# A change to a kernel

A Trainium2 kernel in Tile. Each change is traced through the code before it is run; then its result is given, and at the end why.

## The inputs

From the reference program:

~~~python
kernel_name = 'mk_decoder_preln_d2_seqx_r8_a07fb5'
~~~

The reference program's inputs, by name, type and shape:

~~~text
x: float32 [1, 1024, 128]
ctx_768: float32 [1, 6404, 96]
L0_attn_w_q: float32 [128, 128]
L0_attn_w_k: float32 [128, 128]
L0_attn_w_v: float32 [128, 128]
L0_attn_w_o: float32 [128, 128]
L0_xattn_wq: float32 [128, 128]
L0_xattn_bq: float32 [128]
L0_xattn_wk: float32 [96, 128]
L0_xattn_bk: float32 [128]
L0_xattn_wv: float32 [96, 128]
L0_xattn_bv: float32 [128]
L0_xattn_wo: float32 [128, 128]
L0_xattn_bo: float32 [128]
L0_ffn_rw1: float32 [128, 512]
L0_ffn_rb1: float32 [512]
L0_ffn_rw2: float32 [512, 8]
L0_ffn_rb2: float32 [8]
L0_ffn_W1: float32 [8, 128, 512]
L0_ffn_b1: float32 [8, 512]
L0_ffn_W2: float32 [8, 512, 128]
L0_ffn_b2: float32 [8, 128]
L1_attn_Wq: float32 [128, 128]
L1_attn_bq: float32 [128]
L1_attn_Wdown: float32 [128, 32]
L1_attn_bdown: float32 [32]
L1_attn_Wup: float32 [32, 256]
L1_attn_bup: float32 [256]
L1_attn_Wout: float32 [128, 128]
L1_attn_bout: float32 [128]
L1_xattn_w_q: float32 [128, 1024]
L1_xattn_w_kv: float32 [96, 2048]
L1_xattn_w_out: float32 [1024, 128]
L1_xattn_b_out: float32 [128]
L1_ffn_Wg: float32 [128, 8]
L1_ffn_bg: float32 [8]
L1_ffn_W1: float32 [8, 128, 512]
L1_ffn_W2: float32 [8, 512, 128]
L1_ffn_W3: float32 [8, 128, 512]
~~~

## The kernel

This version passes the check below. Parts that the changes do not touch are left out, as marked.

~~~python
from collections import deque
from contextlib import ExitStack
import numpy as np
import concourse.bass as bass
import concourse.tile as tile
from concourse import mybir
from concourse.masks import make_identity
FP = mybir.dt.float32
FPR = mybir.dt.float32r
BF = mybir.dt.bfloat16
I32 = mybir.dt.int32
AF = mybir.ActivationFunctionType
ALU = mybir.AluOpType
AX = mybir.AxisListType
PSUM = bass.MemoryType.PSUM
DRAM = bass.MemoryType.DRAM
T = 1024
TH = 512
E = 128
H = 16
HP = 8
DH = 8
SK = 6404
NKT = 51
CTX = 96
NE = 8
FF = 512
NC = FF // 128
EPS = 1e-5
D_LO = 1e-26
# ... lines 31 to 36 stand in the diff
    return min(128, s - 128 * j)
class Task:
    def __init__(self, gen):
        self.gen, self.done = gen, False
    def step(self):
        if not self.done:
            try:
                next(self.gen)
            except StopIteration:
                self.done = True
    def finish(self):
        while not self.done:
            self.step()
class Parts:
    def __init__(self, t):
        self.t, self.at = t, 0
    def tile(self, shape, dtype, name):
        n = int(np.prod(shape[1:]))
        a = self.t[0:shape[0], self.at:self.at + n]
        self.at += n
        d = " ".join(f"d{i}" for i in range(len(shape) - 1))
        return a.rearrange(f"p ({d}) -> p {d}", **{f"d{i}": v for i, v in enumerate(shape[1:])}) if len(shape) > 2 else a
class Decoder:
    def __init__(self, tc, io, out, exact_max, flags=None):
        self.tc, self.nc, self.io, self.out = tc, tc.nc, io, out
# ... lines 62 to 64 left out
        self.pre = "g_" if exact_max else "f_"
        self.tasks = deque()
    def pool(self, ctx, name, bufs=1, **kw):
        if "space" not in kw:
            kw["reuse_waits"] = "tile"
        return ctx.enter_context(self.tc.tile_pool(name=self.pre + name, bufs=bufs, **kw))
    def mm(self, out, lhsT, rhs, start=True, stop=True, **kw):
        self.nc.tensor.matmul(out=out, lhsT=lhsT, rhs=rhs, start=start, stop=stop, **kw)
    def sc(self, name="sc"):
        return self.ps.tile([128, 2, 512], FP, name=name, tag="sc")
    def bank(self, name="acc"):
        return self.pa.tile([128, 512], FP, name=name, tag="acc")
    def wk(self, i, name, dtype=FP):
        return self.wkp.tile([128, TH], dtype, name=name, tag=f"s{i}")
    def spawn(self, gen):
        t = Task(gen)
        self.tasks.append(t)
        return t
    def tick(self, n=1):
        for _ in range(n):
            while self.tasks and self.tasks[0].done:
                self.tasks.popleft()
            if self.tasks:
                self.tasks[0].step()
    def need(self, *tasks):
        for t in tasks:
            t.finish()
    def run(self):
        with ExitStack() as ctx:
            self.setup(ctx)
            with ExitStack() as cr:
                with ExitStack() as cb:
                    self.open_l0(cb)
                    with ExitStack() as cq:
                        self.open_a0(cq)
                        pre = [Task(self.a0_pre(h)) for h in range(2)]
                        kv0 = [Task(self.k0_steps()), Task(self.v0_steps())]
                        pre[0].step()
                        self.init_l0()
                        self.need(pre[0])
                        self.load_ops(self.a0, 0, TH, 0)
                        for _ in range(8):
                            kv0[0].step()
                        self.need(pre[1])
                        self.load_ops(self.a0, 0, TH, 4)
                        self.tasks.extend(kv0)
                        self.attend8(0, TH, True, self.a0, tick=1, lag=2,
                                     ahead=lambda: self.load_ops(self.a0, 1, T, 0))
                        self.need(kv0[0])
                        pre = Task(self.chain(self.tail8(0, self.a0), self.x0_pre(0)))
                        self.tasks.appendleft(pre)
                        self.attend8(1, T, True, self.a0, lag=2,
                                     ahead=lambda: (self.need(pre), self.load_ops(self.x0, 0, SK, 0)))
                        self.need(*kv0)
                    pre = self.spawn(self.chain(self.tail8(1, self.a0), self.x0_pre(1)))
                    self.attend8(0, SK, False, self.x0,
                                 ahead=lambda: self.load_ops(self.x0, 1, SK, 0))
                    self.need(pre)
                    self.open_ffn0(cr)
                    pre = self.spawn(self.chain(self.tail8(0, self.x0), self.norm_steps(0), self.router0(0)))
                    self.attend8(1, SK, False, self.x0)
                    self.need(pre)
                ca = ctx.enter_context(ExitStack())
# ... lines 128 to 149 stand in the diff
    def pause(self, n):
        for _ in range(n):
            yield
    def store(self, h):
        self.nc.sync.dma_start(
            out=self.out.rearrange("o (t p) d -> p (o t) d", p=128)[:, 4 * h:4 * h + 4, :], in_=self.x[h])
    def setup(self, ctx):
        nc = self.nc
        c = self.const = self.pool(ctx, "const")
        self.xp = self.pool(ctx, "xres", bufs=2)
        self.pp = self.pool(ctx, "p", bufs=6)
        self.lnp = self.pool(ctx, "ln", bufs=1)
        self.wkp = self.pool(ctx, "wk", bufs=1)
        self.ps = self.pool(ctx, "ps", bufs=3, space=PSUM)
        self.pa = self.pool(ctx, "acc", bufs=2, space=PSUM)
        self.x = [None, None]
        self.xT = [None, None]
        self.xn = [None, None]
        xin = self.io["x"].rearrange("o (t p) d -> p (o t) d", p=128)
        for h in range(2):
            self.x[h] = self.xp.tile([128, 4, E], FP, name="x", tag=f"x{h}")
# ... lines 171 to 175 left out
        self.onesb = c.tile([128, 128], BF, name="onesb")
        nc.vector.memset(self.onesb, 1.0)
# ... lines 178 to 211 left out
    def norm_steps(self, h):
# ... lines 213 to 218 left out
        xn = self.lnp.tile([128, 4, E], FP, name="ln_xn", tag=f"xn{h}")
        xT = self.lnp.tile([128, TH], FP, name="ln_xT", tag=f"xT{h}")
# ... lines 221 to 231 left out
        tp = self.sc("tp")
# ... lines 233 to 235 left out
        self.xn[h], self.xT[h] = xn, xT
# ... lines 237 to 253 left out
    def head_norms(self, src, n, dst):
        sq = self.wkp.tile([128, TH], BF, name="sq", tag="sq")
# ... lines 256 to 272 left out
    def q_steps(self, L, h, qT, kmx):
        nc = self.nc
        q6 = self.wkp.tile([128, 6, TH], BF, name="q6", tag="q6")
# ... lines 276 to 289 left out
    def open_l0(self, ctx):
        nc, io = self.nc, self.io
        sp = self.pool(ctx, "l0")
        kp = self.pool(ctx, "l0_k")
        t2 = self.pool(ctx, "l0_t2", bufs=2)
        dp = self.pool(ctx, "l0_d", space=DRAM)
        self.ctxT = kp.tile([CTX + 1, SK], FP, name="ctxT")
# ... lines 297 to 325 left out
        self.a0["V"] = [sp.tile([128, 4 * VW + 24], FP, name=f"va{h}") for h in range(2)]
        self.V0 = sp.tile([128, NKT * VW + 24], FP, name="V0")
    def open_a0(self, ctx):
        qp = self.pool(ctx, "a0_q")
        self.a0["Q"] = [qp.tile([128, 4, 2, TH], BF, name=f"qb{i}") for i in range(2)]
    def init_l0(self):
        nc = self.nc
        for n, Q in ((0, self.a0["Q"][0]), (1, self.a0["Q"][1]), (2, self.x0["Q"][0]), (3, self.x0["Q"][1])):
            Q = Q if n < 2 else Q.unsqueeze(1)
# ... lines 335 to 340 left out
        for V in (*self.a0["V"], self.V0):
# ... lines 342 to 347 left out
    def a0_pre(self, h):
        nc, L = self.nc, self.a0
        yield from self.norm_steps(h)
        xT, w = self.xT[h], L["w"]
        pj = self.sc("pj")
# ... lines 353 to 360 left out
        if not self.exact:
            sq = L["t2"].tile([128, 2, TH], BF, name="ksq", tag="ksq", bufs=1)
# ... lines 363 to 384 left out
        pv = self.sc("pv")
# ... lines 386 to 389 left out
    def k0_steps(self):
# ... lines 391 to 393 left out
        for c in range(nch):
            n = min(T, SK - T * c)
            sl = slice(T * c, T * c + n)
            pj = self.sc("pk").rearrange("p a b -> p (a b)")
# ... lines 398 to 405 left out
            if not self.exact:
                sq = L["t2"].tile([128, T], BF, name="ksq", tag="ksq", bufs=1)
# ... lines 408 to 424 left out
    def v0_steps(self):
        nc, w = self.nc, self.kvw
        vv = self.v_view(self.V0)[:, :, :, 0:DH]
        for j0 in range(0, NKT, 4):
            pv = self.sc("pv")
# ... lines 430 to 443 left out
    def x0_pre(self, h):
        nc, L = self.nc, self.x0
        yield from self.norm_steps(h)
        pj = self.sc("pj")
# ... lines 448 to 461 left out
        for hh in range(2):
# ... lines 463 to 483 left out
    def attend8(self, h, s, causal, L, tick=1, lag=1, ahead=None):
        nc = self.nc
        nk = (s + 127) // 128
# ... lines 487 to 493 left out
        accs, P = {}, {}
# ... lines 495 to 501 left out
        def scores(i):
            p, js = groups[i]
            Kt, Qt = fetch(p)
            if self.exact and js[0] == 0:
                self.max_rows8(h, s, causal, Kt, Qt)
            for j in js:
                kw, off = ktile(j, s), offset(j)
                sc = self.sc()
                diag = causal and 128 * j >= TH * h
                for hh in range(2):
                    self.mm(sc[0:kw, hh, off:TH], Kt[:, 128 * j:128 * j + kw], Qt[:, hh, off:TH], stop=not diag)
                    if diag:
                        w = 128 * j - TH * h - off
                        self.mm(sc[:, hh, off:off + w + 128], self.identb, self.tri[:, 128 - w:256],
                                start=False, stop=True)
                t = P[(i, j)] = self.pp.tile([128, 2, TH], FP, name="P", tag="P")
                nc.scalar.activation(t[0:kw, :, off:TH], sc[0:kw, :, off:TH], AF.Exp, scale=ISQ8)
        def pv(i):
            p, js = groups[i]
            if p not in accs:
                accs[p] = self.bank()
            a = accs[p]
            for hh in range(2):
                for j in js:
                    kw = ktile(j, s)
                    off = offset(j)
                    g = 32 * (2 * hh + j % 2)
                    c = 9 * (2 * p + hh)
                    V, o = Vt(j)
                    self.mm(a[g:g + 32, off:TH], V[0:kw, o + c:o + c + 32], P[(i, j)][0:kw, hh, off:TH],
                            start=j < 2, stop=j == lastj[j % 2])
            for j in js:
                del P[(i, j)]
            if i % npg == npg - 1:
                ae = L["t2"].tile([128, TH], FP, name="ae", tag="ae")
                nc.vector.tensor_copy(ae, a)
                nc.sync.dma_start(out=L["od"][h][p].rearrange("g r n -> (g r) n"), in_=ae)
# ... lines 539 to 547 left out
    def tail8(self, h, L):
# ... lines 549 to 555 left out
        base = self.x[h]
        if L["bo"] is not None:
            base = self.wk(4, "xb").rearrange("p (t d) -> p t d", d=E)
# ... lines 559 to 569 left out
        xn = self.xp.tile([128, 4, E], FP, name="x", tag=f"x{h}")
# ... lines 571 to 586 left out
        for hh in range(2):
# ... lines 588 to 618 left out
        tp = self.sc("nmp")
# ... lines 620 to 626 left out
    def gates(self, pool, lg, bias, tri):
        nc = self.nc
        sh = [128, 4, NE, NE]
# ... lines 630 to 653 left out
        g = pool.tile(s3, FP, name="gate")
        nc.vector.tensor_tensor(g, ex, rd.unsqueeze(2).broadcast_to(s3), ALU.mult)
        return g
    def tri_mask(self, pool):
# ... lines 658 to 660 left out
        nc.gpsimd.affine_select(out=t, in_=t, pattern=[[1, NE], [-1, NE]], compare_op=ALU.is_gt, fill=0.0,
                                base=0, channel_multiplier=0)
        return t
    def gate_T(self, pool, g):
# ... lines 665 to 667 left out
        gT = pool.tile([NE, TH], FP, name="gateT")
        self.nc.vector.tensor_copy(gT, gp[0:NE, 0, :])
        return gT
    def mm3(self, out, w, x, start=True, stop=True):
        self.mm(out, w[0], x[0], start=start, stop=False)
        self.mm(out, w[0], x[1], start=False, stop=False)
        self.mm(out, w[1], x[0], start=False, stop=stop)
# ... lines 675 to 687 left out
        d = dpool.tile([NE, TH], FP, name="gd", tag="gd")
        self.nc.sync.dma_start(out=d, in_=gT)
        return d
    def untranspose(self, yT, base, dst):
        tp = self.sc("ut")
        for t in range(4):
            self.nc.tensor.transpose(tp[:, 0, 128 * t:128 * t + 128], yT[:, 128 * t:128 * t + 128], self.ident)
        self.nc.vector.tensor_tensor(dst, tp[:, 0, :].rearrange("p (t d) -> p t d", d=E), base, ALU.add)
    def open_ffn0(self, ctx):
        io = self.io
        kw = dict(side="right")
        wp = self.pool(ctx, "f0_w", **kw)
        F = self.f0 = dict(we=self.pool(ctx, "f0_we", bufs=3, **kw), e={}, s={}, gate={})
# ... lines 701 to 712 left out
        F = self.f0
# ... lines 714 to 716 left out
    def load0(self, i):
        F = self.f0
        if i >= 2 * NE or (i >= NE and i < NE + F["nb"]) or i in F["e"]:
            return
        e = F["order"][i][1]
        t = F["e"][i] = F["we"].tile([128, 2, FF], FP, name="we", tag="we")
        self.nc.sync.dma_start(out=t[:, 0, :], in_=self.io["f0_W1"][e])
        self.nc.sync.dma_start(out=t[:, 1, :].rearrange("p (c d) -> p c d", d=E),
                               in_=self.io["f0_W2"][e].rearrange("(c p) d -> p c d", p=128))
    def expert0(self, i):
        F = self.f0
        if i >= 2 * NE:
            return
        e = F["order"][i][1]
        if i < NE or i >= NE + F["nb"]:
            if i not in F["s"]:
                self.load0(i)
                F["s"][i] = F["s"][e, "last"] = self.split_w(F["sp"], F["e"].pop(i), i < 2)
            return F["s"][i]
        return F["s"][e, "last"]
    def router0(self, hf):
        nc, F = self.nc, self.f0
        xT, bb = self.xT[hf], F["bb"]
        hr = []
        for c in range(0, NC, 2):
            pj = self.sc("h")
            for i in range(2):
                self.mm(pj[:, i, :], F["rw1"][:, 128 * (c + i):128 * (c + i) + 128], xT)
            for i in range(2):
                h = self.wk(c + i, "hr")
                nc.scalar.activation(h, pj[:, i, :], AF.Relu, bias=bb[:, c + i:c + i + 1])
                hr.append(h)
            yield
        yield from self.pause(2)
        lg = self.sc("lg")[:, 0, 0:4 * NE].rearrange("p (t e) -> p t e", e=NE)
        for t in range(4):
            for c in range(NC):
                self.mm(lg[:, t, :], hr[c][:, 128 * t:128 * t + 128], F["rw2"][:, c, :], start=c == 0, stop=c == NC - 1)
        tp = Parts(self.wkp.tile([128, 3 * TH], FP, name="g", tag="q6"))
        g = self.gates(tp, lg, F["rb2"], F["tri"])
        yield from self.pause(3)
# ... lines 758 to 827 stand in the diff
        A = self.a1 = dict(wp=wp)
        A["tp"] = self.pool(ctx, "a1_t", bufs=1)
        A["bp"] = self.pool(ctx, "a1_b", bufs=1)
        A["lp"] = self.pool(ctx, "a1_l")
        for nme, shp in (("a1_wq", [128, 256]), ("a1_bq", [1, 256]), ("a1_wd", [128, 32]), ("a1_wu", [33, 384]),
                         ("a1_bd", [32, 1]), ("a1_rope", [128, 8, 2, DH]), ("a1_wo", [128, E])):
            A[nme] = self.load(wp, nme, shp)
        A["bo"] = self.bcast_row(wp, io["a1_bo"], E, "a1_bo")
    def attn1(self, hf):
        nc, A = self.nc, self.a1
        tp, bp = A["tp"], A["bp"]
        yield from self.norm_steps(hf)
        xT = self.xT[hf]
        base = A["lp"].tile([128, 4, E], FP, name="xb")
        nc.gpsimd.tensor_tensor(base, self.x[hf], A["bo"].unsqueeze(1).broadcast_to([128, 4, E]), ALU.add)
        lat = A["lp"].tile([33, TH], FP, name="lat")
        nc.gpsimd.memset(lat[32:33, :], 1.0)
        pj = self.sc("pj")
        self.mm(pj[0:32, 0, :], A["a1_wd"], xT)
        nc.vector.tensor_scalar(lat[0:32, :], pj[0:32, 0, :], A["a1_bd"], None, ALU.add)
        xn = self.xp.tile([128, 4, E], FP, name="x", tag=f"x{hf}")
# ... lines 849 to 852 left out
        def project(t):
            ts = slice(128 * t, 128 * t + 128)
            pj = self.sc("pj")
# ... lines 856 to 868 left out
        def probs(t):
            qk = qks.pop(t)
            s = tp.tile([128, H, H], FP, name="s")
            for i in (1, 0):
                hs = slice(8 * i, 8 * i + 8)
# ... lines 874 to 889 left out
        def mix(t):
# ... lines 891 to 893 left out
            for i in range(2):
                hs = slice(8 * i, 8 * i + 8)
                pv = bp.tile(hd, FP, name="pv", tag="pr", bufs=2)
# ... lines 897 to 906 left out
            for i in range(2):
                nc.vector.tensor_reduce(o[:, 8 * i:8 * i + 8], pvs[i], AX.X, ALU.add)
                yield
            nc.vector.tensor_tensor(o, o, rd.unsqueeze(2).broadcast_to([128, H, DH]), ALU.mult)
            yield
        def out(t):
            po = self.sc("po")
            nc.tensor.transpose(po[:, 0, 0:128], os.pop(t).rearrange("p h d -> p (h d)"), self.ident)
# ... lines 915 to 917 left out
            self.mm(po[:, 1, 0:E], oT, A["a1_wo"])
            nc.vector.tensor_tensor(xn[:, t, :], base[:, t, :], po[:, 1, 0:E], ALU.add)
# ... lines 920 to 927 left out
                yield from out(t - 1)
            yield from mix(t)
        yield from out(3)
        self.x[hf] = xn
        yield from self.norm_steps(hf)
# ... lines 933 to 955 stand in the diff
        def weights(p):
            t = W[p] = wp.tile([128, 4, 128], FP, name="w", tag="w")
            nc.sync.dma_start(out=t, in_=io["x1_w"][p])
# ... lines 959 to 973 stand in the diff
            kt = K[(p, c)] = kp.tile([128, 2, 512], FPR, name="kt", tag="kt")
            for hh in range(2):
                a = slice(64 * hh, 64 * hh + 64)
                b = slice(64 - 64 * hh, 128 - 64 * hh)
                nc.scalar.copy(kt[a, hh, 0:w], pk[a, 0:w])
                nc.vector.tensor_tensor(kt[b, hh, 0:w], pk[a, 0:w], kt[a, hh, 0:w].bitcast(FP), ALU.subtract)
# ... lines 980 to 986 stand in the diff
                pn = ps[:, 1, :]
                for i in range(n):
# ... lines 989 to 1000 stand in the diff
                self.mm(pv[0:kw, i, :], cx[:, 128 * i:128 * i + kw], W[p][0:CTX, 1, :])
                n += kw == 128
            if n:
                nc.vector.tensor_copy(vt[:, 0:n, :], pv[:, 0:n, :])
            if kw < 128:
                nc.vector.tensor_copy(vt[0:kw, n, :], pv[0:kw, n, :])
        def query(p, hh, hf):
            pq = self.sc("pq")[:, 0, :]
            for r in range(2):
                self.mm(pq[64 * r:64 * r + 64, :], W[p][:, 2, 64 * hh:64 * hh + 64], self.xT[hf])
            qp = X[f"q{p % 2}"]
            hi = qp.tile([128, TH], FPR, name="qhi", tag=f"hi{hh}{hf}")
            lo = qp.tile([128, TH], FPR, name="qlo", tag=f"lo{hh}{hf}")
            nc.scalar.copy(hi, pq)
            nc.vector.tensor_tensor(lo, pq, hi.bitcast(FP), ALU.subtract)
            Q[(p, hh, hf)] = (hi, lo)
            if self.exact:
                return
            if hh == 0:
                qn[(p, hf)] = sm.tile([128, TH], BF, name="qsq", tag=f"qsq{hf}", bufs=1)
            a = slice(64 * hh, 64 * hh + 64)
            nc.scalar.activation(qn[(p, hf)][a, :], pq[a, :], AF.Square)
        def bound(p, hfs):
            b = sm.tile([128, 2], FP, name="bias", tag=f"bias{hfs[0]}")
            for hf in hfs:
                bias[(p, hf)] = b
# ... lines 1027 to 1030 left out
            for i, hf in enumerate(hfs):
                self.mm(pn[32 * i:32 * i + 32, 0, :], self.half2, qn[(p, hf)])
            n = 32 * len(hfs)
            n2 = sm.tile([128, 2], FP, name="n2", tag="n2")
# ... lines 1035 to 1039 left out
                nc.tensor.transpose(tp[:, i, :], n2[:, i:i + 1], self.ident)
            mx = sm.tile([1, 2, 32], FP, name="mx", tag="mx")
            nc.vector.tensor_reduce(mx, tp.rearrange("o a (g r) -> o a r g", g=4), AX.X, ALU.max)
            pr = sm.tile([1, 2], FP, name="pr", tag="pr")
            nc.vector.tensor_tensor(pr, mx[:, 0, 0:2], mx[:, 1, 0:2], ALU.mult)
            nc.gpsimd.tensor_tensor(pr, pr, self.half[0:1, :].broadcast_to([1, 2]), ALU.pow)
# ... lines 1046 to 1052 stand in the diff
                hi, lo = Q[(p, hh, hf)]
                m = sm.tile([128, 4], FP, name="xm", tag="xm")
                for t in range(4):
                    mc = sm.tile([128, 16], FP, name="xmc", tag="xmc")
                    for c in range(NCH):
                        w = min(512, SK - 512 * c)
                        sc = self.sc("sx")[:, 0, :]
                        for i, qq in enumerate((hi, lo)):
                            self.mm(sc[:, 0:w], qq[:, 128 * t:128 * t + 128], K[(p, c)][:, hh, 0:w],
                                    start=i == 0, stop=i == 1)
                        nc.vector.tensor_reduce(mc[:, c:c + 1], sc[:, 0:w], AX.X, ALU.max)
                    nc.vector.tensor_reduce(m[:, t:t + 1], mc[:, 0:NCH], AX.X, ALU.max)
                self.neg_rows(sm, X["dp"], m, [t3[i:i + 1, :] for i in range(3)])
        def scores(p, j, hfs):
            c, i = j // 4, j % 4
            kw = ktile(j, SK)
# ... lines 1069 to 1086 stand in the diff
            for hf in hfs:
                if j == 0:
# ... lines 1089 to 1106 stand in the diff
            for hh in range(2):
                self.mm(ps[64 * hh:64 * hh + 64, 0, :], self.ones[:, 0:64], den[hh][:, hf, :])
            rd = self.wk(2 + hf, "rd")
            nc.vector.reciprocal(rd, ps[:, 0, :])
            nc.vector.tensor_tensor(ae, ae, rd, ALU.mult)
            yield
            yield
            for t in range(4):
                self.mm(ps[:, 1, 128 * t:128 * t + 128], ae[:, 128 * t:128 * t + 128], W[p][:, 3, :])
# ... lines 1116 to 1155 stand in the diff
                    if j == 11 + (11 * c) // 4:
                        key_chunk(p + 1, c)
                for hf in range(2):
# ... lines 1159 to 1173 stand in the diff
        F = self.f1 = dict(we=self.pool(ctx, "f1_we", bufs=2), e={}, s={})
        F["dp"] = self.pool(ctx, "f1_d", bufs=2, space=DRAM)
        F["wg"] = self.load(wp, "f1_Wg", [128, NE])
        F["bg"] = self.bcast_row(wp, io["f1_bg"], NE, "f1_bg")
        F["tri"] = self.tri_mask(wp)
        F["order"] = [(0, e) for e in range(NE)] + [(1, (e + NE - 4) % NE) for e in range(NE)]
        F["nb"] = 4
        for i in range(2):
            self.load1(i)
    def open_ffn1_rest(self, ctx):
        F = self.f1
        kw = dict(side="right")
        F["sp"] = self.pool(ctx, "f1_s", bufs=F["nb"], **kw)
        F["hp"] = self.pool(ctx, "f1_h", bufs=2, **kw)
        F["tp"] = self.pool(ctx, "f1_t", bufs=2, **kw)
    def load1(self, i):
        F = self.f1
        if i >= 2 * NE or (i >= NE and i < NE + F["nb"]) or i in F["e"]:
            return
        e = F["order"][i][1]
        t = F["e"][i] = F["we"].tile([128, 3, FF], FP, name="we", tag="we")
        self.nc.sync.dma_start(out=t[:, 0, :], in_=self.io["f1_W1"][e])
        self.nc.sync.dma_start(out=t[:, 1, :], in_=self.io["f1_W3"][e])
        self.nc.sync.dma_start(out=t[:, 2, :].rearrange("p (c d) -> p c d", d=E),
                               in_=self.io["f1_W2"][e].rearrange("(c p) d -> p c d", p=128))
    def expert1(self, i):
        F = self.f1
        if i >= 2 * NE:
            return
        e = F["order"][i][1]
        if i < NE or i >= NE + F["nb"]:
            if i not in F["s"]:
                self.load1(i)
# ... lines 1207 to 1213 stand in the diff
        order = [e for h, e in F["order"] if h == hf]
        base = tp.tile([128, 4, E], FP, name="xb")
        nc.gpsimd.tensor_tensor(base, self.x[hf], xtok, ALU.add)
        lg = self.bank("lg")[:, 0:4 * NE].rearrange("p (t e) -> p t e", e=NE)
        for t in range(4):
            self.mm(lg[:, t, :], xT[:, 128 * t:128 * t + 128], F["wg"])
        self.expert1(i0)
        g = self.gates(tp, lg, F["bg"], F["tri"])
        gT = self.gate_T(tp, g)
        gd = self.gate_rows(F["dp"], gT)
        y = self.bank("y")
        X = {}
        def inputs(i):
            if i >= NE:
                return
            G = tp.tile([128, TH], FP, name="G", tag="G", bufs=2)
            e = order[i]
            nc.sync.dma_start(out=G, in_=gd[e:e + 1, :].broadcast_to([128, TH]))
            x = self.wk(6 + i % 2, "xg")
            nc.vector.tensor_tensor(x, xT, G, ALU.mult)
            xs = X[i] = [tp.tile([128, TH], FPR, name=f"xs{k}", tag=f"xs{k}") for k in range(2)]
            nc.scalar.copy(xs[0], x)
            nc.vector.tensor_tensor(xs[1], x, xs[0].bitcast(FP), ALU.subtract)
        def hidden(i):
            w = self.expert1(i0 + i)
            xs = X.pop(i)
            out = []
            for c in range(0, NC, 2):
                ab = []
                for k in range(2):
                    ps = self.sc("ab")
                    for m in range(2):
                        s = slice(128 * (c + m), 128 * (c + m) + 128)
                        self.mm3(ps[:, m, :], [v[:, k, s] for v in w], xs)
                    ab.append(ps)
                sg = self.pp.tile([128, 2, TH], FP, name="sg", tag="P")
                nc.scalar.activation(sg, ab[0], AF.Silu)
                h = self.pp.tile([128, 2, TH], FP, name="h", tag="P")
                nc.vector.tensor_tensor(h, sg, ab[1], ALU.mult)
                hh, hl = (hp.tile([128, 2, TH], FPR, name=n, tag=f"{n}{c}") for n in ("hh", "hl"))
                nc.scalar.copy(hh, h)
                nc.vector.tensor_tensor(hl, h, hh.bitcast(FP), ALU.subtract)
                out += [(hh[:, m, :], hl[:, m, :]) for m in range(2)]
            return out
        inputs(0)
        inputs(1)
        self.expert1(i0 + 1)
        hs = {0: hidden(0)}
        for i in range(NE):
            self.load1(i0 + i + 3)
            self.expert1(i0 + i + 2)
            inputs(i + 2)
            if i + 1 < NE:
                hs[i + 1] = hidden(i + 1)
            h = hs.pop(i)
            w = [s[:, 2, :].rearrange("p (c d) -> p c d", d=E) for s in self.expert1(i0 + i)]
            for c in range(NC):
                self.mm3(y, [v[:, c, :] for v in w], h[c], start=i == 0 and c == 0,
                         stop=i == NE - 1 and c == NC - 1)
        yT = tp.tile([128, TH], FP, name="yT")
        nc.scalar.copy(yT, y)
# ... lines 1275 to 1280 stand in the diff
    d = {}
    d["x"] = a["x"]
    d["ctxT"] = c(np.concatenate([a["ctx_768"][0].T, np.ones((1, SK), a["x"].dtype)]))
    d["a0_w"] = c(np.stack([a["L0_attn_w_q"].T, a["L0_attn_w_k"].T, a["L0_attn_w_v"].T,
                           a["L0_attn_w_o"].T], axis=1))
# ... lines 1286 to 1291 left out
    d["f0_rw2"] = c(a["L0_ffn_rw2"].reshape(4, 128, NE).transpose(1, 0, 2))
    d["f0_b1"] = c(np.concatenate([a["L0_ffn_rb1"].reshape(4, 128).T,
                                   a["L0_ffn_b1"].reshape(NE * 4, 128).T], axis=1))
# ... lines 1295 to 1300 left out
    wk, bk = up[:, :, 0].reshape(32, 128), bu[:, 0].reshape(128)
# ... lines 1302 to 1305 left out
    d["a1_wu"] = c(np.concatenate([np.concatenate([wk, wk[:, perm], up[:, :, 1].reshape(32, 128)], axis=1),
# ... lines 1307 to 1328 left out
def decoder_kernel(tc, io, out):
    nc = tc.nc
    with ExitStack() as ctx:
# ... lines 1332 to 1335 left out
        with tc.tile_pool(name="flag_ps", bufs=1, space=PSUM) as pp:
# ... lines 1337 to 1349 left out
def kernel(**inputs):
# ... lines 1351 to 1354 left out
    io = {n: nc.dram_tensor(f"in_{n}", a.shape, mybir.dt.from_np(a.dtype), kind="ExternalInput").ap()
# ... lines 1356 to 1362 left out
~~~

## The check

Each version is built for the chip and then run in the instruction-level simulator with its race detector on. The run must end, and the outputs must be finite and agree with the reference within bounds. A version can fail by a data race, a semaphore race, a deadlock, NaN or inf, wrong values, a read of memory that it has not written, or a refusal by the build. The simulator fills memory that was never written with NaN and refuses most reads of bytes that still belong to an earlier tile. Tile gives a tile its slot at its first write; tiles of one tag take their slots in the order in which the code first writes them, while other ready work may be reordered; a deadlock over slots is found when the kernel is built.

## Change 1, to the kernel above

~~~diff
--- before.py
+++ after.py
@@ -31,6 +31,8 @@
 D_HI = 1e30
 VW = 9 * H
 NFLAG = 32
+LAG_FIRST = 22
+LAG_LAST = 12
 ISQ8 = float(1.0 / np.sqrt(np.float32(8.0)))
 NEG = -3.0e38
 def ktile(j, s):
@@ -128,22 +130,13 @@
                 self.open_attn1(ca)
                 self.open_ffn0_rest(cr)
                 pre = self.spawn(self.chain(self.tail8(1, self.x0), self.norm_steps(1), self.router0(1)))
-                self.ffn0(0, 1)
-                self.need(pre)
-                pre = self.spawn(self.attn1(0))
-                self.ffn0(1, 2)
-                self.need(pre)
+                rest = self.ffn0(pre)
             with ExitStack() as cr:
                 self.open_x1(cr)
-                pre = self.spawn(self.attn1(1))
-                self.xattn1(ctx, ca, pre)
+                self.xattn1(ctx, ca, rest)
             with ExitStack() as cr:
                 self.open_ffn1_rest(cr)
-                for h in range(2):
-                    self.need(Task(self.norm_steps(h)))
-                for h in range(2):
-                    self.ffn1(h)
-                    self.store(h)
+                self.ffn1()
     def chain(self, *gens):
         for g in gens:
             yield from g
@@ -758,70 +751,80 @@
         gT = self.gate_T(tp, g)
         F["gate"][hf] = gT, self.gate_rows(F["dp"], gT)
         yield
-    def ffn0(self, hf, rate):
+    def ffn0(self, pre):
         nc, F = self.nc, self.f0
-        xT, bb, tp, hp = self.xT[hf], F["bb"], F["tp"], F["hp"]
-        i0 = NE * hf
-        order = [e for h, e in F["order"] if h == hf]
-        self.expert0(i0)
-        xs = [tp.tile([128, TH], FPR, name=f"xs{i}", tag=f"xs{i}") for i in range(2)]
-        nc.scalar.copy(xs[0], xT)
-        nc.vector.tensor_tensor(xs[1], xT, xs[0].bitcast(FP), ALU.subtract)
-        def hidden(i):
-            w = [s[:, 0, :] for s in self.expert0(i0 + i)]
-            bcol = NC + NC * order[i]
-            out = []
+        bb, tp, hp = F["bb"], F["tp"], F["hp"]
+        xs, G, hs, acc = {}, {}, {}, {}
+        N = 2 * NE
+        todo = []
+        def inputs(hf):
+            xs[hf] = [tp.tile([128, TH], FPR, name="xs", tag=f"xs{hf}{i}") for i in range(2)]
+            nc.scalar.copy(xs[hf][0], self.xT[hf])
+            nc.vector.tensor_tensor(xs[hf][1], self.xT[hf], xs[hf][0].bitcast(FP), ALU.subtract)
+        def hidden(n):
+            hf, e = F["order"][n]
+            w = [s[:, 0, :] for s in self.expert0(n)]
+            out = hs[n] = []
             for c in range(0, NC, 2):
                 pj = self.sc("h")
                 h = self.pp.tile([128, 2, TH], FP, name="h", tag="P")
-                hh, hl = (hp.tile([128, 2, TH], FPR, name=n, tag=f"{n}{c}") for n in ("hh", "hl"))
+                hh, hl = (hp.tile([128, 2, TH], FPR, name=k, tag=f"{k}{c}") for k in ("hh", "hl"))
                 for i in range(2):
                     s = slice(128 * (c + i), 128 * (c + i) + 128)
-                    self.mm3(pj[:, i, :], [v[:, s] for v in w], xs)
+                    self.mm3(pj[:, i, :], [v[:, s] for v in w], xs[hf])
                 for i in range(2):
-                    b = bb[:, bcol + c + i:bcol + c + i + 1]
-                    nc.scalar.activation(hh[:, i, :], pj[:, i, :], AF.Relu, bias=b)
-                    nc.scalar.activation(h[:, i, :], pj[:, i, :], AF.Relu, bias=b)
+                    k = NC + NC * e + c + i
+                    nc.scalar.activation(hh[:, i, :], pj[:, i, :], AF.Relu, bias=bb[:, k:k + 1])
+                    nc.scalar.activation(h[:, i, :], pj[:, i, :], AF.Relu, bias=bb[:, k:k + 1])
                 nc.vector.tensor_tensor(hl, h, hh.bitcast(FP), ALU.subtract)
                 out += [(hh[:, i, :], hl[:, i, :]) for i in range(2)]
-                self.tick(rate)
-            return out
-        gT, gd = F["gate"][hf]
-        self.load0(i0 + 3)
-        hs = {0: hidden(0)}
-        self.expert0(i0 + 1)
-        self.load0(i0 + 4)
-        acc = tp.tile([128, TH], FP, name="acc", tag="acc")
-        G = {}
-        def gate(i):
-            if i < NE:
-                G[i] = tp.tile([128, TH], FP, name="G", tag="G", bufs=2)
-                e = order[i]
-                nc.sync.dma_start(out=G[i], in_=gd[e:e + 1, :].broadcast_to([128, TH]))
-        for i in range(2):
-            gate(i)
-        for i in range(NE):
-            if i + 1 < NE:
-                hs[i + 1] = hidden(i + 1)
-            self.expert0(i0 + i + 2)
-            self.load0(i0 + i + 5)
-            h = hs.pop(i)
-            w = [s[:, 1, :].rearrange("p (c d) -> p c d", d=E) for s in self.expert0(i0 + i)]
+                self.tick(2 if todo else 1)
+        def gate(n):
+            if n < N:
+                hf, e = F["order"][n]
+                G[n] = tp.tile([128, TH], FP, name="G", tag="G", bufs=3)
+                nc.scalar.dma_start(out=G[n], in_=F["gate"][hf][1][e:e + 1, :].broadcast_to([128, TH]))
+        def finish(hf):
+            xn = self.xp.tile([128, 4, E], FP, name="x", tag=f"x{hf}")
+            self.untranspose(acc[hf], self.x[hf], xn)
+            self.x[hf] = xn
+            yield
+        inputs(0)
+        self.expert0(0)
+        self.load0(3)
+        hidden(0)
+        self.expert0(1)
+        self.load0(4)
+        gate(0)
+        gate(1)
+        for n in range(N):
+            hf, e = F["order"][n]
+            if n == NE - 2:
+                self.need(pre)
+                inputs(1)
+            if n + 1 < N:
+                hidden(n + 1)
+            self.expert0(n + 2)
+            self.load0(n + 5)
+            h = hs.pop(n)
+            w = [s[:, 1, :].rearrange("p (c d) -> p c d", d=E) for s in self.expert0(n)]
             y = self.bank("y")
             for c in range(NC):
                 self.mm3(y, [v[:, c, :] for v in w], h[c], start=c == 0, stop=c == NC - 1)
-            if i == 0:
+            if n % NE == 0:
                 yb = self.sc("yb")[:, 0, :]
-                self.mm(yb, F["b2"], gT)
-                nc.scalar.copy(acc, yb)
+                self.mm(yb, F["b2"], F["gate"][hf][0])
+                acc[hf] = tp.tile([128, TH], FP, name="acc", tag="acc") if hf == 0 else self.wk(6, "acc")
+                nc.scalar.copy(acc[hf], yb)
             gy = tp.tile([128, TH], FP, name="gy", tag="gy")
-            nc.vector.tensor_tensor(gy, y, G.pop(i), ALU.mult)
-            nc.vector.tensor_tensor(acc, acc, gy, ALU.add)
-            gate(i + 2)
-            self.tick(rate)
-        xn = self.xp.tile([128, 4, E], FP, name="x", tag=f"x{hf}")
-        self.untranspose(acc, self.x[hf], xn)
-        self.x[hf] = xn
+            nc.vector.tensor_tensor(gy, y, G.pop(n), ALU.mult)
+            nc.vector.tensor_tensor(acc[hf], acc[hf], gy, ALU.add)
+            gate(n + 2)
+            if n == NE:
+                self.need(Task(finish(0)))
+                todo.append(self.spawn(self.attn1(0)))
+            self.tick(2 if todo else 1)
+        return todo[0], self.spawn(self.chain(finish(1), self.attn1(1)))
     def open_attn1(self, ctx):
         io = self.io
         wp = self.pool(ctx, "a1_w")
@@ -933,23 +936,24 @@
     def open_x1(self, ctx):
         X = self.x1 = {}
         kw = dict(side="right")
+        X["kp"] = self.pool(ctx, "x1_k", bufs=15, **kw)
+        X["q0"] = self.pool(ctx, "x1_q0", **kw)
         X["sp"] = self.pool(ctx, "x1_s", **kw)
-        X["kp"] = self.pool(ctx, "x1_k", bufs=15, **kw)
         X["vp"] = self.pool(ctx, "x1_v", bufs=3, **kw)
-        X["q0"] = self.pool(ctx, "x1_q0", **kw)
         X["wp"] = self.pool(ctx, "x1_w", bufs=2, **kw)
         X["cp"] = self.pool(ctx, "x1_c", bufs=2, **kw)
         X["sm"] = self.pool(ctx, "x1_m", bufs=2, **kw)
         if self.exact:
             X["dp"] = self.pool(ctx, "x1_d", bufs=2, space=DRAM)
         X["bo"] = self.bcast_row(X["sp"], self.io["x1_bo"], E, "x1_bo")
-    def xattn1(self, ctx, ca, other):
+    def xattn1(self, ctx, ca, rest):
         nc, io, X = self.nc, self.io, self.x1
         sp, kp, vp, wp, cp, sm = (X[k] for k in ("sp", "kp", "vp", "wp", "cp", "sm"))
         NCH = (SK + 511) // 512
         den = [sp.tile([128, 2, TH], FP, name=f"den{i}") for i in range(2)]
         W, C, K, V, Q, bias, sqs, nk, acc, P, qn = {}, {}, {}, {}, {}, {}, {}, {}, {}, {}, {}
         xacc = [None, None]
+        more = {}
         def base(hf):
             xacc[hf] = self.xp.tile([128, 4, E], FP, name="x", tag=f"x{hf}")
             nc.gpsimd.tensor_tensor(xacc[hf], self.x[hf], X["bo"].unsqueeze(1).broadcast_to([128, 4, E]), ALU.add)
@@ -959,15 +963,24 @@
             if not self.exact:
                 nk[p] = sm.tile([128, 4], FP, name="nk", tag="nk")
                 nc.vector.memset(nk[p], 0.0)
-        def ctx_chunk(p, c, tag):
+        def ctx_chunk(c, tag):
             c %= NCH
             w = min(512, SK - 512 * c)
             t = C[(c, tag)] = cp.tile([CTX, 512], FP, name="cc", tag=tag)
             nc.sync.dma_start(out=t[:, 0:w], in_=io["ctxT"][0:CTX, 512 * c:512 * c + w])
+        def ctx_first(c):
+            if c < NCH:
+                w = min(1024, SK - 512 * c)
+                t = self.pp.tile([128, 2 * TH], FP, name="cc", tag="P")
+                nc.sync.dma_start(out=t[0:CTX, 0:w], in_=io["ctxT"][0:CTX, 512 * c:512 * c + w])
+                C[(c, "ck")], C[(c + 1, "ck")] = t[0:CTX, 0:512], t[0:CTX, 512:1024]
         def key_chunk(p, c):
             w = min(512, SK - 512 * c)
             cx = C.pop((c, "ck"))
-            ctx_chunk(p, c + 1, "ck")
+            if p:
+                ctx_chunk(c + 1, "ck")
+            elif c % 2 == 0:
+                ctx_first(c + 6)
             ps = self.sc("pk")
             pk = ps[:, 0, :]
             self.mm(pk[:, 0:w], W[p][0:CTX, 0, :], cx[:, 0:w])
@@ -980,7 +993,13 @@
             if self.exact:
                 return
             sq = sm.tile([128, 512], BF, name="sq", tag=f"sq{c % 4}", bufs=1)
-            nc.scalar.activation(sq[:, 0:w], pk[:, 0:w], AF.Square)
+            if p == 0 and c % 2:
+                nc.scalar.activation(sq[:, 0:w], pk[:, 0:w], AF.Square)
+            else:
+                for hh in range(2):
+                    a = slice(64 * hh, 64 * hh + 64)
+                    k = kt[a, hh, 0:w].bitcast(FP)
+                    nc.gpsimd.tensor_tensor(sq[a, 0:w], k, k, ALU.mult)
             sqs[c % 4] = (sq, w)
             if c % 4 == 3 or c == NCH - 1:
                 n = c % 4 + 1
@@ -989,12 +1008,21 @@
                     s_, w_ = sqs[i]
                     self.mm(pn[32 * i:32 * i + 32, 0:w_], self.half2, s_[:, 0:w_])
                 nc.vector.tensor_reduce(nk[p][0:32 * n, c // 4:c // 4 + 1], pn[0:32 * n, 0:w], AX.X, ALU.max)
+        def value_tile(p, c):
+            i = c % 7
+            if p in (0, HP - 1) and i >= 3:
+                if i == 3:
+                    return self.wk(4, "vt").rearrange("p (t d) -> p t d", d=128)
+                if i == 4:
+                    more["v"] = self.wkp.tile([128, 3, 4, 128], FP, name="vt", tag="q6")
+                return more["v"][:, i - 4]
+            return vp.tile([128, 4, 128], FP, name="vt", tag="vt")
         def value_chunk(p, c):
             w = min(512, SK - 512 * c)
             cx = C.pop((c, "cv"))
-            ctx_chunk(p, c + 1, "cv")
+            ctx_chunk(c + 1, "cv")
             pv = self.sc("pv")[:, 0, :].rearrange("p (t d) -> p t d", d=128)
-            vt = V[(p, c)] = vp.tile([128, 4, 128], FP, name="vt", tag="vt")
+            vt = V[(p, c)] = value_tile(p, c)
             n = 0
             for i in range((w + 127) // 128):
                 kw = min(128, w - 128 * i)
@@ -1046,7 +1074,7 @@
             pb = pn[:, 1, 256:258]
             self.mm(pb, self.ones[0:1, :], pr)
             nc.vector.tensor_scalar(b, pb, -0.125, None, ALU.mult)
-        sh = {}
+        sh, first = {}, {}
         def max_pass(p, hf):
             for hh in range(2):
                 t3 = sh[(hh, hf)] = sm.tile([3, TH], BF, name="shr", tag=f"shr{hh}{hf}", bufs=1)
@@ -1069,18 +1097,23 @@
             if self.exact and j == 0:
                 for hf in hfs:
                     max_pass(p, hf)
+            both = len(hfs) == 2
             for hh in range(2):
-                sc = self.sc()
+                if both or hh == 0:
+                    sc = self.sc()
+                    t = self.pp.tile([128, 2, TH], FP, name="P", tag="P")
                 for hf in hfs:
+                    o = P[(p, j, hf, hh)] = t[:, hf if both else hh, :]
+                    so = sc[0:kw, hf if both else hh, :]
                     for k in range(2):
-                        self.mm(sc[0:kw, hf, :], K[(p, c)][:, hh, 128 * i:128 * i + kw], Q[(p, hh, hf)][k],
+                        self.mm(so, K[(p, c)][:, hh, 128 * i:128 * i + kw], Q[(p, hh, hf)][k],
                                 start=k == 0, stop=k == 1 and not self.exact)
                     if self.exact:
-                        self.mm(sc[0:kw, hf, :], self.onesb[0:3, 0:kw], sh[(hh, hf)], start=False, stop=True)
-                t = P[(p, j, hfs, hh)] = self.pp.tile([128, 2, TH], FP, name="P", tag="P")
-                s = slice(hfs[0], hfs[-1] + 1)
+                        self.mm(so, self.onesb[0:3, 0:kw], sh[(hh, hf)], start=False, stop=True)
+                s = slice(0, 2) if both else slice(hh, hh + 1)
                 nc.scalar.activation(t[0:kw, s], sc[0:kw, s], AF.Exp, scale=0.125,
                                      bias=bias[(p, hfs[0])][0:kw, hh:hh + 1])
+                P[(p, j, hh)] = t[:, s]
         def pv(p, j, hfs):
             c, i = j // 4, j % 4
             kw = ktile(j, SK)
@@ -1089,18 +1122,22 @@
                     acc[(p, hf)] = self.bank()
                 for hh in range(2):
                     self.mm(acc[(p, hf)][64 * hh:64 * hh + 64, :], V[(p, c)][0:kw, i, 64 * hh:64 * hh + 64],
-                            P[(p, j, hfs, hh)][0:kw, hf, :], start=j == 0, stop=j == NKT - 1)
+                            P.pop((p, j, hf, hh))[0:kw], start=j == 0, stop=j == NKT - 1)
             s = slice(hfs[0], hfs[-1] + 1)
             for hh in range(2):
-                t = P[(p, j, hfs, hh)]
+                t = P[(p, j, hh)]
+                d = den[hh][:, s]
                 if j == 1:
-                    nc.vector.tensor_tensor(den[hh][:, s], P[(p, 0, hfs, hh)][:, s], t[:, s], ALU.add)
+                    nc.vector.tensor_tensor(d, first[(p, hfs, hh)], t, ALU.add)
                 elif j > 1:
-                    nc.vector.tensor_tensor(den[hh][0:kw, s], den[hh][0:kw, s], t[0:kw, s], ALU.add)
+                    nc.vector.tensor_tensor(d[0:kw], d[0:kw], t[0:kw], ALU.add)
+                else:
+                    first[(p, hfs, hh)] = t
             if j == NKT - 1:
                 for hf in hfs:
                     ae = acc[(p, hf, "sb")] = self.wk(hf, "ae")
                     nc.scalar.copy(ae, acc[(p, hf)])
+                    self.spawn(finish(p, hf)).step()
         def finish(p, hf):
             ae = acc[(p, hf, "sb")]
             ps = self.sc("pd")
@@ -1116,40 +1153,35 @@
             nc.vector.tensor_tensor(xacc[hf], xacc[hf], ps[:, 1, :].rearrange("p (t d) -> p t d", d=E), ALU.add)
             yield
             yield from self.check_den(rd, 1.0 / D_HI, 1.0 / D_LO)
-        seq = [(0, j, (0,)) for j in range(NKT)] + [(0, j, (1,)) for j in range(NKT)]
-        seq += [(p, j, (0, 1)) for p in range(1, HP) for j in range(NKT)]
+        def apart(p, lag):
+            for j in range(NKT + lag):
+                if j < NKT:
+                    yield p, j, (0,)
+                if j >= lag:
+                    yield p, j - lag, (1,)
+        seq = list(apart(0, LAG_FIRST))
+        seq += [(p, j, (0, 1)) for p in range(1, HP - 1) for j in range(NKT)]
+        seq += list(apart(HP - 1, LAG_LAST))
+        steps = [seq[n:n + 2] for n in range(0, len(seq), 2)]
         weights(0)
-        ctx_chunk(0, 0, "ck")
-        ctx_chunk(0, 0, "cv")
+        for c in range(0, 6, 2):
+            ctx_first(c)
+        ctx_chunk(0, "cv")
         for c in range(NCH):
             key_chunk(0, c)
+            self.tick()
+        value_chunk(0, 0)
+        ctx_chunk(0, "ck")
+        self.need(rest[0])
         base(0)
         for hh in range(2):
             query(0, hh, 0)
         bound(0, (0,))
-        value_chunk(0, 0)
-        for n, (p, j, hfs) in enumerate(seq):
-            if (p, j, hfs) == (0, 0, (1,)):
-                self.need(other)
-                ca.close()
-                X["q1"] = self.pool(ctx, "x1_q1")
-                base(1)
-                for hh in range(2):
-                    query(0, hh, 1)
-                bound(0, (1,))
-            if (p, j) == (6, 0):
-                self.open_ffn1(ctx)
-            scores(p, j, hfs)
-            if n:
-                pv(*seq[n - 1])
-                if seq[n - 1][1] == NKT - 1:
-                    for hf in seq[n - 1][2]:
-                        self.spawn(finish(seq[n - 1][0], hf)).step()
-            if j % 4 == 1 and j // 4 + 1 < NCH:
-                value_chunk(p, j // 4 + 1)
-            if j == 49 and p == 0 and hfs == (0,):
-                value_chunk(0, 0)
-            if p + 1 < HP and hfs != (0,):
+        def ahead(p, j, hfs):
+            if hfs[0] == 0:
+                if j % 4 == 1 and j // 4 + 1 < NCH:
+                    value_chunk(p, j // 4 + 1)
+            if hfs[-1] == 1 and p + 1 < HP:
                 if j == 10:
                     weights(p + 1)
                 for c in range(NCH):
@@ -1159,15 +1191,31 @@
                     for hh in range(2):
                         if j == 20 + 4 * hf + 2 * hh:
                             query(p + 1, hh, hf)
-                if j == 47:
+                if j == 46:
                     bound(p + 1, (0, 1))
-                if j == 49:
+                if j == 48:
                     value_chunk(p + 1, 0)
+        for n, step in enumerate(steps + [[]]):
+            for p, j, hfs in step:
+                if (p, j, hfs) == (0, 0, (1,)):
+                    self.need(rest[1])
+                    ca.close()
+                    X["q1"] = self.pool(ctx, "x1_q1")
+                    base(1)
+                    for hh in range(2):
+                        query(0, hh, 1)
+                    bound(0, (1,))
+                if (p, j, hfs[0]) == (6, 0, 0):
+                    self.open_ffn1(ctx)
+                scores(p, j, hfs)
+            for u in steps[n - 1] if n else []:
+                pv(*u)
+            for u in step:
+                ahead(*u)
+                self.tick()
+        self.x = xacc
+        while self.tasks:
             self.tick()
-        pv(*seq[-1])
-        self.x = xacc
-        for hf in range(2):
-            self.need(self.spawn(finish(HP - 1, hf)))
     def open_ffn1(self, ctx):
         nc, io = self.nc, self.io
         wp = self.pool(ctx, "f1_w")
@@ -1207,7 +1255,7 @@
                 F["s"][i] = F["s"][e, "last"] = self.split_w(F["sp"], F["e"].pop(i), i < 2)
             return F["s"][i]
         return F["s"][e, "last"]
-    def ffn1(self, hf):
+    def ffn1_half(self, hf):
         nc, F = self.nc, self.f1
         xT, xtok, tp, hp = self.xT[hf], self.xn[hf], F["tp"], F["hp"]
         i0 = NE * hf
@@ -1275,6 +1323,12 @@
         xn = self.xp.tile([128, 4, E], FP, name="x", tag=f"x{hf}")
         self.untranspose(yT, base, xn)
         self.x[hf] = xn
+    def ffn1(self):
+        for h in range(2):
+            self.need(Task(self.norm_steps(h)))
+        for h in range(2):
+            self.ffn1_half(h)
+            self.store(h)
 def layouts(inp):
     a = {k: np.ascontiguousarray(np.asarray(v)) for k, v in inp.items()}
     c = np.ascontiguousarray
~~~

### Trace

1. Hunks in order.
 - Constants `LAG_FIRST = 22`, `LAG_LAST = 12`.
 - `run`: `ffn0(pre)` covers both halves and returns two tasks; `xattn1` takes `rest`.
 - `ffn0`: one loop over N = 16 experts; tags `xs{hf}{i}`, `G` (3 slots), `acc`, `s6`; the gate DMA moves to the scalar queue.
 - `open_x1`: pool order only.
 - `xattn1`: `ctx_first` places context chunks in tag `P`; squares move partly to gpsimd; `value_tile` spreads V over `vt`, `s4`, `q6`; `P` keys and layout change; `apart` interleaves the halves for heads 0 and 7; units are taken two per step.
 - `ffn1` is renamed and wrapped.

2. `ffn0`. Is the gate of half 1 there in time? `gate(n + 2)` first needs half 1 at n = 6 (expert index 8). At n == NE - 2 = 6, `self.need(pre)` has run the router and `inputs(1)` follows. `hidden(8)` is called at n = 7, after that. G: indices 0 and 1 before the loop, then each trip pops one and adds one, so two are live against three slots. `acc[1]` is `wk(6)`, written by `nc.scalar.copy(acc[hf], yb)` before the first add. `finish(0)` reads `acc[0]` after expert 7. This closes.

3. `finish(1)` is chained ahead of `attn1(1)`, behind `attn1(0)` in the queue. `base(0)` follows `need(rest[0])`, and `base(1)` follows `need(rest[1])`, so both read the updated `self.x`. `ca.close()` also follows `rest[1]`. This closes.

4. `ctx_first`. NCH = 13. Chunks 0, 2, 4 are loaded, then c = 0, 2, 4, 6 load 6, 8, 10, 12; c = 8 gives 14, which is skipped. Chunk 12: w = min(1024, 6404 - 6144) = 260, and `key_chunk(0, 12)` reads 260 columns. Every chunk read is written, at most four tiles are live against six, and `ctx_chunk(0, "ck")` supplies head 1.

5. Gpsimd squares: `k = kt[a, hh, 0:w].bitcast(FP)` is SBUF, written by `nc.scalar.copy(kt[a, hh, 0:w], pk[a, 0:w])`, and `sq` is SBUF. The Trainium skill's PSUM page bars GpSimd from PSUM, and no PSUM operand is here. Both halves of 64 partitions are written. This closes.

6. Step pairing. Head 0 gives 102 units, heads 1 to 6 give 306, head 7 gives 102: 510 units, 255 steps. In head 0 the first 22 units are half 0 alone (11 steps); after that each step is (j, half 0), (j - 22, half 1). Heads 1 to 6 hold 51 units each, so pairs straddle heads. `bound(p+1)` at 46 and `value_chunk(p+1, 0)` at 48 run before the step that scores (p+1, 0), whichever parity. This closes.

7. P slots in the middle heads. `self.pp` has bufs=6. A step of two double units writes four tiles before the previous step's four are read by `pv`. Do eight against six block? `pv(*u)` of the previous step depends on finished scores and V tiles already there and on no newer P tile, so it is ready work that can run while the third new exp waits. Slots return. This closes, and it shows what the safety needs: `pv` of the older units must not itself wait for a newer P tile.

8. K slots: 15 against 13 per head. `key_chunk(p+1, c)` runs at j = 11 + 11c//4; for c = 12 that is 44, and it takes chunk 10's slot, last read by scores at j = 43. In head 0 the trigger is half 1's j, also after 43. This closes.

9. V slots in head 0. `i = c % 7`: 0–2 go to `vt` (3 slots), 3 to `s4`, and 4–6 are slices of one tile `more["v"]`, tag `q6`, in `wkp` with bufs=1. Chunks 4, 5, 6 share the first tile. At c = 11, i = 4 again, so a new `q6` tile is made; chunk 12 is its second slice.
 - `vt`: chunk 7 reuses chunk 0. Half 1 last reads chunk 0 at j = 3, which is when half 0 is at 25; chunk 7 is first read at 28. Closes.
 - `s4`: chunk 10 reuses chunk 3, last read by half 1 at 15 (half 0 at 37); first read at 40. Closes.
 - `q6`: chunk 11 is written by the `value_chunk` call at half 0's j = 41 and first read by `pv(0, 44, (0,))`. The old tile holds chunk 6, read by half 1 at j = 24..27. Half 1 reaches 27 in the step where half 0 is at 49.

10. Can reordering bridge that gap? The new tile needs the whole old tile released, so chunk 11 waits for `pv(0, 27, (1,))`. That needs the P tile of unit (27, half 1). In head 0 each unit makes one P tile: `if both or hh == 0:` with `both` false. The first writes come in code order: 44, h22, 45, h23, 46, h24, 47, h25, 48, h26, 49, h27, where h marks half 1.
 - Half 1's tiles h22..h26 read chunks 5 and 6, which exist, so their `pv` runs and their slots return.
 - Half 0's tiles 44, 45, 46, 47 need chunk 11; 48 and 49 need chunk 12 in the same new tile. None of these six can be consumed.
 - At h27 the held tiles are 44, 45, 46, 47, 48, 49: six of six slots.

11. Could something free a slot? `pv` pops the entry from `P`, but release needs its matmul, which reads `V[(p, c)]`. The denominator add alone does not release the tile. No other tile of tag `P` is made in this window, and no `bufs=` is given on the `P` tile. Could h27 take its slot ahead of 49? In the step, `scores(49, half 0)` is called before `scores(27, half 1)`, and tiles of one tag are first written in that order. So the cycle is: h27's exp waits for a P slot, which waits for `pv(44)`, which waits for chunk 11 in `q6`, which waits for the old `q6` tile, which waits for `pv` of h27. It closes on itself.

12. Head 7, lag 12: half 0 at 44 meets half 1 at 32, past 27, so its `q6` reuse is free. `ffn1` only wraps the old order. `self.x = xacc` before the last ticks binds the same tiles, and `finish` for the last units is spawned in `pv`; the loop `while self.tasks` drains them.

13. Weighing. Steps 2 to 8 and 12 give no fault. Step 10 gives a cycle over slots fixed by counts, independent of schedule: six stranded P tiles against six slots, in head 0 near j = 49. The forecast is a deadlock over slots, found when the kernel is built. The left-out lines do not touch these tags in this window as far as the printed lines show.

Verdict before the run: it deadlocks (chance of passing: 7 in 100).

### Result

The version deadlocked.

~~~text
DeadlockException: Deadlock detected!
Tile w_11204 (needed by I-11205, InstDMACopy from kernel.py::962) is waiting for a slot of tag 'w' (without tag= or offset=, a tile's tag is its name) of pool 'f_x1_w' (bufs=2); all of that tag's slots are held by w_8813, w_9936.
Tile nk_12578 (needed by I-12579, InstMemset from kernel.py::965) is waiting for a slot of tag 'nk' (without tag= or offset=, a tile's tag is its name) of pool 'f_x1_m' (bufs=2); all of that tag's slots are held by nk_11206, nk_9938.
Tile we_20938 (needed by I-20939, InstDMACopy from kernel.py::1243) is waiting for a slot of tag 'we' (without tag= or offset=, a tile's tag is its name) of pool 'f_f1_we' (bufs=2); all of that tag's slots are held by we_17924, we_17928.
Tile n2_13604 (needed by I-13605, InstMemset from kernel.py::1063) is waiting for a slot of tag 'n2' (without tag= or offset=, a tile's tag is its name) of pool 'f_x1_m' (bufs=2); all of that tag's slots are held by n2_10853, n2_12221.
Tile vt_10213 (needed by I-10218, InstTensorCopy from kernel.py::1032) is waiting for a slot of tag 'q6' of pool 'f_wk' (bufs=1); all of that tag's slots are held by vt_9348.
Tile cc_10967 (needed by I-10968, InstDMACopy from kernel.py::970) is waiting for a slot of tag 'cv' of pool 'f_x1_c' (bufs=2); all of that tag's slots are held by cc_10361, cc_10890.
Tile cc_10562 (needed by I-10563, InstDMACopy from kernel.py::970) is waiting for a slot of tag 'ck' of pool 'f_x1_c' (bufs=2); all of that tag's slots are held by cc_10393, cc_10494.
Tile pk_10496 (needed by I-10497, InstMatmult from kernel.py::74) is waiting for a slot of tag 'sc' of pool 'f_ps' (bufs=3); all of that tag's slots are held by pv_10212, pv_10363, sc_10478.
Tile P_10479 (needed by I-10482, InstActivation from kernel.py::1114) is waiting for a slot of tag 'P' (without tag= or offset=, a tile's tag is its name) of pool 'f_p' (bufs=6); all of that tag's slots are held by P_10294, P_10338, P_10370, P_10415, P_10439, P_10471.
[cut]
~~~

## Trying a fix

Steps 10 and 11 found it: `vt_10213` waits for tag `q6`, held by `vt_9348`, while `P_10479` faces six held `P` slots. The excerpt is cut. A repair needs h27 written before half 0 fills them; `LAG_FIRST` sets that distance, and 16 strands none.

~~~diff
--- before.py
+++ after.py
@@ -32,5 +32,5 @@
 VW = 9 * H
 NFLAG = 32
-LAG_FIRST = 22
+LAG_FIRST = 16
 LAG_LAST = 12
 ISQ8 = float(1.0 / np.sqrt(np.float32(8.0)))
~~~

Half 1 now reaches 27 right after half 0 writes 43, so the old `q6` tile is released before unit 44 asks for chunk 11. A lag up to 21 fits by count; 16 leaves all six `P` slots moving. Reuse of `vt` and `s4` in head 0 only gets earlier readers, and K's trigger still follows half 1's own j, as in step 8. The risk is `need(rest[1])` and `ca.close()` falling six units of half 0 sooner, or a fault in later heads that the first one hid. Chance of passing: 80 in 100.

The patched version passed the check.

The run confirms that a shorter lag clears the slot cycle and that no second fault shows under the check; the patched version was not run on a chip. The patch cures the fault and keeps the interleaving. It gives up six units of half 0's lead before `need(rest[1])`. The limit of 21 was only counted, not run. Head 7, with `LAG_LAST = 12`, needs no mending.

## Why change 1 failed

The deciding rule, from the stated check, is that a tile gets its slot at its first write, in code order within a tag. A tile that holds several chunks is freed only with the last of them. Before the change, each half of head 0 ran through all its units alone and V used only the `vt` slots. No older chunk waited for a lagging half while the leading half filled `P`.

On a chip. The build stops while the instructions are being ordered, so no program exists and nothing reaches a chip.

The trace in hindsight. The forecast of a deadlock was right, and steps 9 to 11 decided it. The result settles step 11's question whether half 1's tile could overtake unit 49: it could not. It also shows all three `sc` slots held, which the trace did not list. Step 12's claim that head 7's reuse is free was not tested by the failing run; the patched version, which leaves `LAG_LAST = 12` alone, passed the check and bears it out. The same pass fits steps 2 to 8, which found no fault. Step 6 describes the steps of head 0 too broadly: half 0 ends at j = 50, so the last 22 units of half 1 fill 11 steps of their own. The cycle lies before them, so the forecast does not change. Step 13 leans on left-out lines not using these tags there.

To carry over. When two streams share buffered chunks at a lag, compute for each slot when the lagging stream reads the old content last, counting a multi-chunk tile as freed only with its last chunk. Then count the leading tiles that need the new content and pile up before that read, and leave the lagging stream at least one slot of their tag.
